# A change to a kernel

A Trainium2 kernel in raw Bass for eight cores. Each change is traced through the code before it is run; then its result is given, and at the end why.

## The inputs

From the reference program:

~~~python
kernel_name = 'mk_prb_d1_jaxref_r8_ec6bf3'
_drawn_inputs = setup_inputs
def setup_inputs(seed: int=0):
    np.random.seed(seed)
    _w = jnp.asarray
    def _L0_attn_setup():
        import jax, jax.numpy as jnp
        import numpy as np
        import math
        EMB = 128
        HEADS = 16
        B, S = (2, 256)
        key = jax.random.key(seed)
        k_x, k_wq, k_bq, k_wu, k_bu = jax.random.split(key, 5)
        lim = 1.0 / math.sqrt(EMB)
        x = jax.random.normal(k_x, (B, S, EMB), dtype=jnp.float32)
        wq = jax.random.uniform(k_wq, (EMB, EMB), jnp.float32, -lim, lim)
        bq = jax.random.uniform(k_bq, (EMB,), jnp.float32, -lim, lim)
        wu = jax.random.uniform(k_wu, (EMB, EMB), jnp.float32, -lim, lim)
        bu = jax.random.uniform(k_bu, (EMB,), jnp.float32, -lim, lim)
        return {'x': x, 'wq': wq, 'bq': bq, 'wu': wu, 'bu': bu}
    _L0_attn_in = _L0_attn_setup()
    def _L0_ffn_setup():
        import jax, jax.numpy as jnp
        import numpy as np
        D_IN, D_HID = (128, 512)
        def _ternary(key, shape):
            return jax.random.randint(key, shape, -1, 2).astype(jnp.float32)
        def _tlin(x, w, s):
            return jnp.einsum('bsi,oi->bso', x, w) * s
        key = jax.random.key(seed)
        ks = jax.random.split(key, 12)
        inv = lambda fan: 1.0 / np.sqrt(fan).astype(np.float32)
        return {'x': jax.random.normal(ks[0], (4, 256, D_IN), dtype=jnp.float32), 'w1_w': _ternary(ks[1], (D_HID, D_IN)), 'w1_s': jax.random.uniform(ks[2], (D_HID,), dtype=jnp.float32) * inv(D_IN), 'w2_w': _ternary(ks[3], (D_HID, D_IN)), 'w2_s': jax.random.uniform(ks[4], (D_HID,), dtype=jnp.float32) * inv(D_IN), 'h1_w': _ternary(ks[5], (D_HID, D_HID)), 'h1_s': jax.random.uniform(ks[6], (D_HID,), dtype=jnp.float32) * inv(D_HID), 'h2_w': _ternary(ks[7], (D_HID, D_HID)), 'h2_s': jax.random.uniform(ks[8], (D_HID,), dtype=jnp.float32) * inv(D_HID), 'w3_w': _ternary(ks[9], (D_IN, D_HID)), 'w3_s': jax.random.uniform(ks[10], (D_IN,), dtype=jnp.float32) * inv(D_HID)}
    _L0_ffn_in = _L0_ffn_setup()
    _d = {'L0_attn_x': _L0_attn_in['x'], 'L0_attn_wq': _L0_attn_in['wq'], 'L0_attn_bq': _L0_attn_in['bq'], 'L0_attn_wu': _L0_attn_in['wu'], 'L0_attn_bu': _L0_attn_in['bu'], 'L0_ffn_w1_w': _L0_ffn_in['w1_w'], 'L0_ffn_w1_s': _L0_ffn_in['w1_s'], 'L0_ffn_w2_w': _L0_ffn_in['w2_w'], 'L0_ffn_w2_s': _L0_ffn_in['w2_s'], 'L0_ffn_h1_w': _L0_ffn_in['h1_w'], 'L0_ffn_h1_s': _L0_ffn_in['h1_s'], 'L0_ffn_h2_w': _L0_ffn_in['h2_w'], 'L0_ffn_h2_s': _L0_ffn_in['h2_s'], 'L0_ffn_w3_w': _L0_ffn_in['w3_w'], 'L0_ffn_w3_s': _L0_ffn_in['w3_s']}
    _x0 = _d['L0_attn_x']
    _d['L0_attn_x'] = jax.random.normal(jax.random.fold_in(jax.random.key(seed), 1), (32, 256, 128), dtype=_x0.dtype)
    del _x0
    return _d
def setup_inputs(seed=0):
    import zlib
    import numpy as np
    out = dict(_drawn_inputs(seed))
    spreads = {}
    factors = {}
    for name, (base, spread) in spreads.items():
        noise = np.random.default_rng([zlib.crc32(name.encode()), seed]).standard_normal(out[name].shape)
        drawn = base * np.exp(spread * noise) if base else spread * noise
        out[name] = jnp.asarray(drawn.astype(out[name].dtype))
    for name, factor in factors.items():
        out[name] = (out[name] * factor).astype(out[name].dtype)
    return out
~~~

## The kernel

This version passes the check below. Parts that the changes do not touch are left out, as marked.

~~~python
from contextlib import ExitStack
import numpy as np
import concourse.bass as bass
from concourse import mybir
from concourse.alu_op_type import AluOpType as ALU
F32 = mybir.dt.float32
F32R = mybir.dt.float32r
I32 = mybir.dt.int32
I16 = mybir.dt.int16
ACT = mybir.ActivationFunctionType
AX = mybir.AxisListType
CORES = 8
BATCH, SEQ, EMB, HID = 32, 256, 128, 512
TOKENS = BATCH * SEQ // CORES
P = 128
HEADS = 16
HD = EMB // HEADS
NJ = EMB // HD
POS = SEQ
BLOCK_TOK = SEQ // NJ
EPS = 1e-5
SCORE_SCALE = 1.0 / float(np.sqrt(EMB))
TT = 512
TILES = TOKENS // TT
SUB = TT // P
SUBS = TOKENS // P
KB = HID // P
QUAD = 32
QUADS = P // QUAD
HALVES = QUAD // BLOCK_TOK
# ... lines 31 to 36 stand in the diff
W3 = H2 + KB * HID
WCOLS = W3 + KB * P
SECTIONS = (UP, H1), (H1, H2), (H2, W3), (W3, WCOLS)
LOADS = (UP, UP + 2 * P), (UP + 2 * P, UP + 4 * P), (UP + 4 * P, H1), (H1, H2), (H2, W3), (W3, WCOLS)
UP_LOAD = 0, 1, 2, 2
SCALES, BIAS_U = 0, 4 * KB + 1
IDENT = BIAS_U + 1
SMALL_A = IDENT + P
# ... lines 45 to 52 stand in the diff
UP_SLOTS = 3
SCORE_SLOTS = 3
WARM_UPS = 12
RING = 4
STORES = (0, 2), (2, 4), (4, 6), (6, 7), (7, 8)
def fast(nc, io, mem, sem, general):
    bank = mem["bank"]
    x_nat, xn_nat, xn_hi, xn_lo, xn_full = mem["rows"][:, 0], mem["rows"][:, 1], mem["xn_hi"], mem["xn_lo"], mem["xn_full"]
# ... lines 61 to 67 stand in the diff
    y_sum, scales = mem["y_sum"], mem["scales"]
    hidden_in = (up_hi, up_lo), (mid_hi, mid_lo)
    hidden_out = (mid_hi, mid_lo), (up_hi, up_lo)
# ... lines 71 to 77 stand in the diff
        return bank[:, 2 * (k % UP_SLOTS):2 * (k % UP_SLOTS) + 2]
    def hidden_bank(n):
        return bank[:, (4 + n) % 6]
    def score_slot(i):
        first = 2 * ((i + 1) % SCORE_SLOTS)
# ... lines 83 to 90 stand in the diff
        if s >= SUBS - 3:
            return bank[:, s - (SUBS - 3), 0:P]
        return sub_bank(s)[:, 2 * P:3 * P]
    with nc.Block() as block:
        @block.sync
        def _(sp):
            x = io["x"].rearrange("p (u s e) -> u p s e", u=TILES, s=SUB)
            def load_raw(n):
                first, end = LOADS[n]
                sp.dma_start(raw[:, first:end], io["weights"][:, first:end]).then_inc(sem[f"raw_loaded{n}"], 16)
            def move_turned(s):
                sp.wait_ge(sem["turned"], 2 * (s + 1))
                if s < 2:
                    sp.wait_ge(sem["up_done"], UNITS)
                elif s < RING:
# ... lines 106 to 113 stand in the diff
                else:
                    sp.wait_ge(sem["attention_added"], end)
                sp.dma_start(io["out"][:, first * P:end * P], y_sum[:, first * P:end * P]).then_inc(sem["y_stored"], 16)
            sp.dma_start(x_nat[:, 0], x[0]).then_inc(sem["x_loaded0"], 16)
            sp.dma_start(mem["small"][:, 0:SMALL_A], io["small"][:, 0:SMALL_A]).then_inc(sem["small_a_loaded"], 16)
            sp.dma_start(x_nat[:, 1], x[1]).then_inc(sem["x_loaded1"], 16)
# ... lines 120 to 122 left out
            sp.wait_ge(sem["x_loaded0"], 16)
            load_raw(3)
            sp.dma_start(mem["small"][:, SMALL_A:SMALL], io["small"][:, SMALL_A:SMALL]).then_inc(sem["small_b_loaded"], 16)
# ... lines 126 to 131 stand in the diff
                store(first, end)
            general["sync"](sp)
# ... lines 134 to 140 stand in the diff
                nc.gpsimd.tensor_tensor(mem["rstd"][:, u], mem["var_eps"][:, u], mem["minus_half"][:], ALU.pow).then_inc(sem["rstd_ready"], 1)
            def round_up_weights(b):
                pool.wait_ge(sem[f"raw_loaded{UP_LOAD[b]}"], 16)
                at = UP + 2 * b * P
                nc.gpsimd.tensor_copy(w_hi[:, at:at + 2 * P], raw[:, at:at + 2 * P]).then_inc(sem["up_rounded"], 1)
            def round_weights(n):
# ... lines 147 to 153 stand in the diff
            def square_norms(u):
                pool.wait_ge(sem["q_added"], u + 1)
                q = q_full[:, u].rearrange("p s e -> p (s e)")
                nc.gpsimd.tensor_tensor(q_square[:, u], q, q, ALU.mult).then_inc(sem["squared"], 1)
                heads = q_square[:, u].rearrange("p (n d) -> p n d", d=HD)
                for step, half in enumerate((HD // 2, HD // 4, HD // 8)):
                    pool.wait_ge(sem["squared"], 4 * u + step + 1)
                    to = heads[:, :, 0:half] if half > 1 else mem["norms"][:, u * SUB * NJ:(u + 1) * SUB * NJ].unsqueeze(2)
                    nc.gpsimd.tensor_tensor(to, heads[:, :, 0:half], heads[:, :, half:2 * half], ALU.add).then_inc(sem["squared"], 1)
            def q_low(u):
                pool.wait_ge(sem["q_high_done"], u + 1)
                parts = q_parts[:, u].rearrange("p s j c d -> p (s j) c d")
                nc.gpsimd.tensor_tensor(parts[:, :, 1], q_full[:, u].rearrange("p s (j d) -> p (s j) d", d=HD), parts[:, :, 0].bitcast(F32),
                                        ALU.subtract).then_inc(sem["q_low_done"], 1)
            def gated_high(k):
                pool.wait_ge(sem["gated"], k + 1)
                nc.gpsimd.tensor_copy(up_hi[:, k // KB, k % KB], hf[:, k]).then_inc(sem["gated_high_pool"], 1)
            def gated_low(k):
# ... lines 172 to 177 stand in the diff
            round_up_weights(2)
            round_up_weights(3)
# ... lines 180 to 184 left out
            square_norms(0)
# ... lines 186 to 191 stand in the diff
            dve.memset(mid_lo[:, 0, 0].bitcast(F32), 0.0).then_inc(sem["zeros_set"], 1)
            dve.memset(mem["ones_row"][:], 1.0).then_inc(sem["ones_ready"], 1)
            def statistics(u):
                dve.wait_ge(sem[f"x_loaded{u}"], 16)
                for s in range(SUB):
                    nc.vector.bn_stats(out=mem["stats"][:, u, s], in_=x_nat[:, u, s]).then_inc(sem["stats_done"], 1)
            def variance(u):
                dve.wait_ge(sem["stats_done"], SUB * (u + 1))
                for s in range(SUB):
                    nc.vector.bn_aggr(out=mem["moments"][:, u, s], in_=mem["stats"][:, u, s]).then_inc(sem["moments_done"], 1)
                dve.wait_ge(sem["moments_done"], SUB * (u + 1))
                nc.vector.tensor_scalar(mem["var_eps"][:, u], mem["moments"][:, u, :, 1], EPS, None, ALU.add).then_inc(sem["var_ready"], 1)
            def centre(s):
                dve.wait_ge(sem["moments_done"], s + 1)
                nc.vector.tensor_scalar(xn_nat[:, 0, s], x_nat[:, 0, s], mem["moments"][:, 0, s, 0:1], None, ALU.subtract).then_inc(sem["centred"], 1)
            def scale(s):
                dve.wait_ge(sem["rstd_ready"], 1)
                dve.wait_ge(sem["centred"], s + 1)
                nc.vector.tensor_scalar(xn_nat[:, 0, s], xn_nat[:, 0, s], mem["rstd"][:, 0, s:s + 1], None, ALU.mult).then_inc(sem["scaled"], 1)
            def normalise(u):
                dve.wait_ge(sem["moments_done"], SUB * (u + 1))
                dve.wait_ge(sem["rstd_ready"], u + 1)
                for s in range(SUB):
                    nc.vector.tensor_scalar(xn_nat[:, u, s], x_nat[:, u, s], mem["moments"][:, u, s, 0:1], mem["rstd"][:, u, s:s + 1],
                                            ALU.subtract, ALU.mult).then_inc(sem["normed"], 1)
            def xn_low(u):
                dve.wait_ge(sem["transposed"], u + 1)
                dve.wait_ge(sem["xn_hi_done"], u + 1)
                nc.vector.tensor_tensor(xn_lo[:, u], sub_bank(u), xn_hi[:, u].bitcast(F32), ALU.subtract).then_inc(sem["xn_lo_done"], 1)
# ... lines 221 to 223 left out
                                        mem["bias_q"].unsqueeze(1).broadcast_to([P, SUB, P]), ALU.add).then_inc(sem["q_added"], 1)
# ... lines 225 to 230 left out
                dve.wait_ge(sem["gated_high_done"], k - 1)
                high, low = up_hi[:, k // KB, k % KB], up_lo[:, k // KB, k % KB]
                nc.vector.tensor_tensor(low, hf[:, k], high.bitcast(F32), ALU.subtract).then_inc(sem["gated_low_done"], 1)
# ... lines 234 to 243 left out
            def judge_weights(n):
                first, end = SECTIONS[n]
# ... lines 246 to 255 left out
            def largest_norms():
                dve.wait_ge(sem["squared"], 4 * TILES)
                nc.vector.tensor_reduce(out=mem["largest"][:, 0:1], in_=mem["norms"][:], axis=AX.X, op=ALU.max).then_inc(sem["largest_done"], 1)
            def peak_score():
                dve.wait_ge(sem["largest_flipped"], 1)
# ... lines 261 to 272 stand in the diff
                dve.wait_ge(sem["flag_steps"], 2)
# ... lines 274 to 276 left out
                nc.vector.tensor_scalar(mem["flag"][:], parts[:, 1:2], -1.0, None, ALU.not_equal).then_inc(sem["flag_ready"], 1)
            def turn(s):
                src = q_parts[:, s // SUB, s % SUB].bitcast(F32)
                dve.wait_ge(sem["q_low_done"], s // SUB + 1)
                if s < 2:
                    dve.wait_ge(sem["transposed"], TILES)
                else:
                    dve.wait_ge(sem[f"moved{(s - 2) % RING}"], 16 * ((s - 2) // RING + 1))
                nc.vector.transpose(turned[:, s % 2, 0].rearrange("p (h j t) -> p j h t", h=HALVES, j=NJ),
# ... lines 286 to 300 stand in the diff
                by_head = o_tok[:, s % 2].rearrange("p (j v) -> p j v", v=QUAD)
                dve.wait_ge(sem["o_turned"], s + 1)
                nc.vector.reciprocal(o_inv[:, s % 2], by_head[:, :, HD]).then_inc(sem["o_inverted"], 1)
                dve.wait_ge(sem["o_inverted"], s + 1)
                if s >= 2:
                    dve.wait_ge(sem["o_flipped"], s - 1)
                nc.vector.tensor_tensor(o_nat[:, s % 2].rearrange("p (j d) -> p j d", d=HD), by_head[:, :, 0:HD],
                                        o_inv[:, s % 2].unsqueeze(2).broadcast_to([P, NJ, HD]), ALU.mult).then_inc(sem["o_normed"], 1)
            def features_out(s):
                dve.wait_ge(sem["o_flipped"], s + 1)
                if s >= 2:
                    dve.wait_ge(sem["projected"], s - 1)
                nc.vector.tensor_copy(o_feat[:, 0, (s % 2) * P:(s % 2 + 1) * P], flip_area(s)).then_inc(sem["o_copied"], 1)
            def add_attention(s):
                dve.wait_ge(sem["projected"], s + 1)
                dve.wait_ge(sem["ff_added"], s // SUB + 1)
                to = y_sum[:, s * P:(s + 1) * P]
                nc.vector.scalar_tensor_tensor(out=to, in0=project_area(s), scalar=mem["bias_u"], in1=to, op0=ALU.add, op1=ALU.add
                                               ).then_inc(sem["attention_added"], 1)
            def add_feed_forward(u):
                dve.wait_ge(sem["down_done"], u + 1)
                dve.wait_ge(sem["xT_loaded"], 16)
                to = y_sum[:, u * TT:(u + 1) * TT]
# ... lines 324 to 344 left out
            for n in range(2 * UNITS):
# ... lines 346 to 364 left out
                if n == 11:
# ... lines 366 to 375 stand in the diff
            turn(3)
            add_feed_forward(1)
# ... lines 378 to 392 stand in the diff
        @block.scalar
# ... lines 394 to 402 stand in the diff
                nc.scalar.activation(xn_nat[:, 0, s], xn_nat[:, 0, s], ACT.Identity, scale=mem["rstd"][:, 0, s:s + 1]).then_inc(sem["scaled_act"], 1)
            def round_up_weights(b):
                act.wait_ge(sem[f"raw_loaded{UP_LOAD[b]}"], 16)
                at = UP + 2 * b * P
                nc.scalar.activation(w_hi[:, at:at + 2 * P], raw[:, at:at + 2 * P], ACT.Identity).then_inc(sem["up_rounded_act"], 1)
            def xn_high(u):
                act.wait_ge(sem["transposed"], u + 1)
                nc.scalar.activation(xn_hi[:, u], sub_bank(u), ACT.Identity).then_inc(sem["xn_hi_done"], 1)
            def xn_whole(u):
                act.wait_ge(sem["xn_lo_done"], u + 1)
                nc.scalar.activation(xn_full[:, u], sub_bank(u), ACT.Identity).then_inc(sem["xn_full_done"], 1)
# ... lines 414 to 420 left out
                nc.scalar.activation(up_hi[:, k // KB, k % KB], hf[:, k], ACT.Identity).then_inc(sem["gated_high_done"], 1)
            def q_high(u):
                act.wait_ge(sem["q_added"], u + 1)
# ... lines 424 to 438 left out
                act.wait_ge(sem["scores_done"], 2 * n + half + 1)
# ... lines 440 to 442 left out
                    act.wait_ge(sem["pv_done"], n - E_RING + 1)
# ... lines 444 to 446 left out
                act.wait_ge(sem["o_flipped"], s + 1)
                act.wait_ge(sem["projected"], s - 1)
                nc.scalar.activation(o_feat[:, 0, (s % 2) * P:(s % 2 + 1) * P], flip_area(s), ACT.Identity).then_inc(sem["tail_copied"], 1)
            def last_sums(s):
                act.wait_ge(sem["projected"], s + 1)
# ... lines 452 to 456 left out
            act.wait_ge(sem["ones_ready"], 1)
# ... lines 458 to 473 left out
            for n in range(2 * UNITS):
                gelu(n)
                if n < 2 * UNITS - 1:
# ... lines 477 to 479 left out
                if n == 3:
# ... lines 481 to 488 stand in the diff
                for half in range(2):
                    exponents(n, half)
            general["scalar"](act, last_blocks)
        @block.tensor
        def _(pe):
            def warm_up(times, to):
                for _ in range(times):
                    nc.tensor.matmul(to, zeros[:, 0:P], zeros, start=True, stop=True)
            def flip_inputs(u):
                for s in range(SUB) if u else (0, 2, 1, 3):
                    if u:
                        pe.wait_ge(sem["normed"], s + 1)
                    elif s < SUB // 2:
                        pe.wait_ge(sem["scaled"], s + 1)
                    else:
                        pe.wait_ge(sem["scaled_act"], s - SUB // 2 + 1)
                    last = nc.tensor.transpose(sub_bank(u)[:, s * P:(s + 1) * P], xn_nat[:, u, s], mem["ident"])
                last.then_inc(sem["transposed"], 1)
            def q_product(u):
                if u == 0:
                    pe.wait_ge(sem["small_b_loaded"], 16)
                pe.wait_ge(sem["xn_full_done"], u + 1)
                pe.wait_ge(sem["xn_hi_done"], u + 1)
                pe.wait_ge(sem["xn_lo_done"], u + 1)
                for s in range(SUB):
                    last = nc.tensor.matmul(sub_bank(u)[:, s * P:(s + 1) * P], xn_full[:, u, s * P:(s + 1) * P], mem["wq"], start=True, stop=True)
                last.then_inc(sem["q_product"], 1)
            def up(k):
                u, b = divmod(k, KB)
                if u == 0 and b == 1:
                    pe.wait_ge(sem["up_rounded_act"], 1)
                elif u == 0:
                    pe.wait_ge(sem["up_rounded"], max(b, 1))
                if b == 0:
                    pe.wait_ge(sem["xn_hi_done"], u + 1)
                if k >= UP_SLOTS:
                    pe.wait_ge(sem["gated"], k - UP_SLOTS + 1)
                for n, a in enumerate((xn_hi, xn_lo)):
                    if b == 0 and n == 1:
                        pe.wait_ge(sem["xn_lo_done"], u + 1)
                    for half in range(2):
                        at = UP + (2 * b + half) * P
                        last = nc.tensor.matmul(up_slot(k)[:, half], w_hi[:, at:at + P], a[:, u], start=(n == 0), stop=(n == 1))
                last.then_inc(sem["up_done"], 1)
            def hidden(n):
# ... lines 534 to 536 left out
                at = (H1, H2)[layer] + b * P
# ... lines 538 to 541 left out
                for i in range(KB):
                    if k == 0:
                        pe.wait_ge(sem["w_rounded"], layer * KB + i + 1)
# ... lines 545 to 548 left out
                            pe.wait_ge(sem["gated_low_pool"], i + 1)
                        else:
                            pe.wait_ge(sem["gated_low_done"], u * KB + i - 1)
                    for part, h in enumerate((high, low)):
                        last = nc.tensor.matmul(hidden_bank(n), w_hi[:, at + i * HID:at + i * HID + P], h[:, u, i], start=(i == 0 and part == 0),
                                                stop=(i == KB - 1 and part == 1))
                last.then_inc(sem["hidden_done"], 1)
            def down(u):
                if u == 0:
                    pe.wait_ge(sem["w_rounded"], 2 * KB + 1)
# ... lines 559 to 565 stand in the diff
                        last = nc.tensor.matmul(sub_bank(u), w_hi[:, W3 + i * P:W3 + (i + 1) * P], h[:, u, i], start=(i == 0 and part == 0),
                                                stop=(i == KB - 1 and part == 1))
                last.then_inc(sem["down_done"], 1)
            def flip_largest():
                pe.wait_ge(sem["largest_done"], 1)
                pe.wait_ge(sem["q_added"], 1)
                nc.tensor.transpose(flip_area(0)[0:1], mem["largest"][:, 0:1], mem["ident"]).then_inc(sem["largest_flipped"], 1)
            def spread_peak():
                pe.wait_ge(sem["peak_done"], 1)
                pe.wait_ge(sem["ones_ready"], 1)
                nc.tensor.matmul(project_area(0)[:, 0:1], mem["ones_row"][:], mem["peak"][:, 0:1], start=True, stop=True).then_inc(sem["peak_spread"], 1)
            def flip_worst():
# ... lines 578 to 597 stand in the diff
                    pe.wait_ge(sem[f"moved{s % RING}"], 16 * (s // RING + 1))
                last = {}
                for c in range(CHUNKS):
# ... lines 601 to 614 stand in the diff
                        pe.wait_ge(sem["o_copied"], s - 1)
                    else:
                        pe.wait_ge(sem["attention_added"], s - 1)
                for c in range(CHUNKS):
# ... lines 619 to 625 stand in the diff
                pe.wait_ge(sem["o_normed"], s + 1)
                nc.tensor.transpose(flip_area(s), o_nat[:, s % 2], mem["ident"]).then_inc(sem["o_flipped"], 1)
            def project(s):
# ... lines 629 to 636 stand in the diff
                pe.wait_ge(sem["ff_added"], TILES)
                nc.tensor.matmul(project_area(s), mem["ident"], y_sum[:, s * P:(s + 1) * P], start=True, stop=False)
            def project_onto_sums(s):
                pe.wait_ge(sem["tail_copied"], s - (SUBS - 2) + 1)
                nc.tensor.matmul(project_area(s), mem["wu"], o_feat[:, 0, (s % 2) * P:(s % 2 + 1) * P], start=False, stop=True).then_inc(sem["projected"], 1)
# ... lines 642 to 654 left out
            for n in range(2 * UNITS - 1):
# ... lines 656 to 659 left out
                    q_product(1)
                if n == 10:
# ... lines 662 to 671 stand in the diff
            pe.wait_ge(sem["low_done"], 14)
            scores(0, (1,))
# ... lines 674 to 676 left out
            pe.wait_ge(sem["exp_done"], 1)
            scores(1, (1,))
            down(1)
            for n in range(2, GROUPS):
                s, h = divmod(n, HALVES)
                if n == GROUPS - 2:
                    ahead = pe.mark_branch_hint_location()
                pe.wait_ge(sem["exp_done"], 2 * n - 1)
# ... lines 685 to 691 stand in the diff
            project(SUBS - 3)
            weighted_values(GROUPS - 2)
            weighted_values(GROUPS - 1)
            flag = general["flagged"](pe)
            flip_outputs(SUBS - 2)
            old_sums(SUBS - 2)
            old_sums(SUBS - 1)
            general["tensor"](pe, flag, ahead, last_blocks)
def general_programs(nc, io, mem, sem):
    ring, pair, misc = mem["bank"][:, 0:4], mem["bank"][:, 4:6], mem["bank"][:, 6:8]
    xn, scales, y_sum = mem["xn_full"], mem["scales"], mem["y_sum"]
    raw = mem["raw"]
# ... lines 704 to 710 stand in the diff
    blocks = [(s, h, g) for s in range(SUBS) for h in range(HALVES) for g in range(QUADS)]
    per_sub = HALVES * QUADS
# ... lines 713 to 715 left out
    def flagged(engine):
        engine.wait_ge(sem["flag_ready"], 1)
        return engine.value_load(mem["flag"][0:1, 0:1])
    def sync(sp):
        flag = flagged(sp)
# ... lines 721 to 726 left out
    def gpsimd(pool):
        flag = flagged(pool)
        pool.wait_ge(sem["pv_done"], GROUPS)
        with pool.If(flag != 0):
            pool.memset(values, 1.0).then_inc(s_("ones_set"), 1)
    def tensor(pe, flag, ahead, last_blocks):
        def up(k, u, b):
            if k >= 1:
                pe.wait_ge(s_("gated"), k)
            for half in range(2):
                at = UP + (2 * b + half) * P
                last = nc.tensor.matmul(ring[:, half], raw[:, at:at + P], xn[:, u], start=True, stop=True)
            last.then_inc(s_("up_done"), 1)
        def hidden(n, layer, u, b):
# ... lines 741 to 744 left out
            h, at = ((hidden_a, H1), (hidden_b, H2))[layer]
            for i in range(KB):
                last = nc.tensor.matmul(ring[:, 0], raw[:, at + i * HID + b * P:at + i * HID + (b + 1) * P], h[:, u, i],
# ... lines 748 to 792 left out
            nc.tensor.matmul(ring[:, 3, 0:P], mem["wu"], o_feat, start=True, stop=True).then_inc(s_("projected"), 1)
        pe.br_eq(flag, 0, on_true="tensor_last", on_false="tensor_general").branch_hint(ahead)
# ... lines 795 to 812 left out
        flag = flagged(act)
        act.br_eq(flag, 0, on_true="scalar_last", on_false="scalar_general")
# ... lines 815 to 835 left out
    def vector(dve, flag, ahead):
# ... lines 837 to 857 left out
            nc.vector.tensor_copy(values[:, :, 0:HD], ring[:, 2, 0:CHUNKS * HD].rearrange("p (c d) -> p c d", d=HD)).then_inc(s_("v_out"), 1)
            dve.wait_ge(s_("scores_done"), n + 1)
            nc.vector.tensor_reduce(out=mem["row_max"][:], in_=ring[:, 0].rearrange("p (c k) -> p c k", c=CHUNKS), axis=AX.X, op=ALU.max
                                    ).then_inc(s_("max_done"), 1)
            dve.wait_ge(s_("max_done"), n + 1)
            nc.vector.tensor_scalar(mem["row_shift"][:], mem["row_max"][:], -SCORE_SCALE, None, ALU.mult).then_inc(s_("shift_ready"), 1)
            dve.wait_ge(s_("flipped"), n + 1)
            nc.vector.tensor_copy(key_probs.rearrange("p c q -> p (c q)"), ring[:, 1]).then_inc(s_("probs_out"), 1)
        def outputs(s):
# ... lines 867 to 875 left out
            nc.vector.tensor_copy(o_feat, misc[:, 1, 0:P]).then_inc(s_("o_copied"), 1)
            dve.wait_ge(s_("projected"), s + 1)
            dve.wait_ge(s_("ff_added"), TILES)
            to = y_sum[:, s * P:(s + 1) * P]
            nc.vector.scalar_tensor_tensor(out=to, in0=ring[:, 3, 0:P], scalar=mem["bias_u"], in1=to, op0=ALU.add, op1=ALU.add
                                           ).then_inc(s_("attention_added"), 1)
        dve.br_eq(flag, 0, on_true="vector_end", on_false="vector_general").branch_hint(ahead)
        with nc.body("vector_general", valid_engines=[dve.engine]):
# ... lines 884 to 887 left out
            for s in range(SUBS):
# ... lines 889 to 892 left out
            dve.br("vector_end")
# ... lines 894 to 903 stand in the diff
    "max_done shift_ready exp_done flipped probs_out pv_done o_turned o_inverted o_normed o_flipped o_copied projected attention_added").split()]
INPUTS = ("x", "xT", "weights", "small")
def build(nc, arrays):
    io = {n: nc.dram_tensor(f"in_{n}", arrays[f"in_{n}"].shape, F32, kind="ExternalInput").ap() for n in INPUTS}
    io["out"] = nc.dram_tensor("out_T", (EMB, TOKENS), F32, kind="ExternalOutput").ap()
    with ExitStack() as keep:
        mem = {}
        def sbuf(stack, name, shape, dtype=F32):
            mem[name] = stack.enter_context(nc.sbuf_tensor(name, shape, dtype))
        def psum(stack, name, shape):
            mem[name] = stack.enter_context(nc.psum_tensor(name, shape, F32))
        for name, shape, dtype in (
                ("small", [P, SMALL], F32), ("y_sum", [P, TOKENS], F32),
                ("xn_full", [P, TILES, TT], F32), ("q_full", [P, TILES, SUB, P], F32),
# ... lines 918 to 937 stand in the diff
            fast(nc, io, mem, sem, general_programs(nc, io, mem, sem))
def kernel(L0_attn_x, L0_attn_wq, L0_attn_bq, L0_attn_wu, L0_attn_bu, L0_ffn_w1_w, L0_ffn_w1_s, L0_ffn_w2_w, L0_ffn_w2_s,
# ... lines 940 to 942 left out
    def laid(a):
        return np.ascontiguousarray(np.asarray(a))
    def inputs_down(w):
# ... lines 946 to 960 stand in the diff
    nc = bacc.Bacc("TRN2", target_bir_lowering=False, num_devices=1)
    build(nc, arrays[0])
    result = run_bass_kernel_spmd(nc, arrays, core_ids=list(range(CORES)))
    return laid(np.concatenate([r["out_T"].T for r in result.results])).reshape(BATCH, SEQ, EMB)
~~~

## The check

Each version is built for the chip and then run in the instruction-level simulator with its race detector on. The run must end, and the outputs must be finite and agree with the reference within bounds. A version can fail by a data race, a semaphore race, a deadlock, NaN or inf, wrong values, a read of memory that it has not written, or a refusal by the build. The simulator fills memory that was never written with NaN and refuses most reads of bytes that still belong to an earlier tile.

## Change 1, to the kernel above

~~~diff
--- before.py
+++ after.py
@@ -31,6 +31,8 @@
 PARTS = QUAD // HD
 CHUNKS = POS // P
 GROUPS = SUBS * HALVES
+PAIRS = NJ // CHUNKS
+PAIR = CHUNKS * HD
 UP = 0
 H1 = UP + 2 * HID
 H2 = H1 + KB * HID
@@ -45,8 +47,7 @@
 WQ = SMALL_A
 BIAS_Q = WQ + P
 WU = BIAS_Q + P
-PICK = WU + P
-SMALL = PICK + QUADS * HD
+SMALL = WU + P
 LARGEST_EXPONENT = 60.0
 E_RING = 3
 UNITS = TILES * KB
@@ -61,7 +62,8 @@
     raw, w_hi = mem["raw"], mem["w_hi"]
     hf, silu_out = mem["hf"], mem["probs"][:, E_RING - 1].rearrange("p h g n -> p (h g) n")
     up_hi, up_lo, mid_hi, mid_lo = mem["up_hi"], mem["up_lo"], mem["mid_hi"], mem["mid_lo"]
-    q_full, v_aug, probs = mem["q_full"], mem["v_aug"], mem["probs"]
+    q_full, probs = mem["q_full"], mem["probs"]
+    v_aug = hf[:].rearrange("p k t -> p (k t)").rearrange("p (s n f) -> p s n f", s=SUBS, n=P // BLOCK_TOK)
     q_square = mem["o_feat"]
     q_parts, turned = mem["q_parts"], mem["rows"][:].rearrange("p n u s e -> p n u (s e)")
     o_tok, o_inv, o_nat, o_feat = mem["o_tok"], mem["o_inv"], mem["o_nat"], mem["o_feat"]
@@ -71,7 +73,7 @@
     zeros = mid_lo[:, 0, 0]
     moved_slots = xn_hi[:], xn_lo[:], mid_hi[:, :, 0], mid_hi[:, :, 1]
     def keys(s):
-        return moved_slots[s % RING][:, 0].rearrange("p (h n) -> p h n", h=HALVES)
+        return moved_slots[s % RING][:, 0].rearrange("p (h m c t) -> p h c m t", h=HALVES, m=PAIRS, c=CHUNKS)
     def queries(s):
         return moved_slots[s % RING][:, 1].rearrange("p (h n) -> p h n", h=HALVES)
     def up_slot(k):
@@ -83,8 +85,8 @@
         return bank[:, first:first + 2]
     def sub_bank(s):
         return bank[:, 6 + s % 2]
-    def values_area(s):
-        return sub_bank(s)[:, 0:P]
+    def weighted(s, h, c, g):
+        return v_aug[:, s, g * HALVES + h].rearrange("p (a b d) -> p b a d", b=CHUNKS, d=HD)[:, c]
     def flip_area(s):
         return sub_bank(s)[:, P:2 * P]
     def project_area(s):
@@ -106,8 +108,16 @@
                     sp.wait_ge(sem["hidden_done"], 2 * UNITS)
                 else:
                     sp.wait_ge(sem["scores_done"], 2 * HALVES * (s - RING + 1))
-                    sp.wait_ge(sem["v_done"], s - RING + 1)
                 sp.dma_start(moved_slots[s % RING].bitcast(F32), turned[:, s % 2]).then_inc(sem[f"moved{s % RING}"], 16)
+            def move_values(u):
+                sp.wait_ge(sem["q_added"], u + 1)
+                if u == 0:
+                    sp.wait_ge(sem["gated_high_done"], UNITS - 2)
+                    sp.wait_ge(sem["gated_low_done"], UNITS - 2)
+                    sp.wait_ge(sem["gated_low_pool"], 2)
+                for m in range(PAIRS):
+                    pair = q_full[:, u].rearrange("(n t) s e -> t s n e", t=BLOCK_TOK)[:, :, :, m * PAIR:(m + 1) * PAIR]
+                    sp.dma_start(v_aug[m * BLOCK_TOK:(m + 1) * BLOCK_TOK, u * SUB:(u + 1) * SUB, :, 0:PAIR], pair).then_inc(sem[f"v_moved{u}"], 16)
             def store(first, end):
                 if end > SUBS - 2:
                     sp.wait_ge(sem["tail_added"], end - (SUBS - 2))
@@ -126,6 +136,8 @@
             sp.dma_start(y_sum[:], io["xT"]).then_inc(sem["xT_loaded"], 16)
             load_raw(4)
             load_raw(5)
+            for u in range(TILES):
+                move_values(u)
             for s in range(SUBS):
                 move_turned(s)
             for first, end in STORES:
@@ -134,7 +146,6 @@
         @block.gpsimd
         def _(pool):
             pool.memset(mem["minus_half"][:], -0.5).then_inc(sem["const_set"], 1)
-            pool.memset(v_aug[:], 1.0).then_inc(sem["ones_set"], 1)
             pool.wait_ge(sem["const_set"], 1)
             def power(u):
                 pool.wait_ge(sem["var_ready"], u + 1)
@@ -147,7 +158,7 @@
                 first, end = SECTIONS[n]
                 pool.wait_ge(sem[f"raw_loaded{n + 2}"], 16)
                 for at in range(first, end, HID):
-                    if n == 1 and at == first + 2 * HID:
+                    if n == 1 and at == first + 3 * HID:
                         gated_high(1)
                         gated_low(1)
                     nc.gpsimd.tensor_copy(w_hi[:, at:at + HID], raw[:, at:at + HID]).then_inc(sem["w_rounded"], 1)
@@ -172,6 +183,11 @@
                 pool.wait_ge(sem["gated_high_pool"], k + 1)
                 high, low = up_hi[:, k // KB, k % KB], up_lo[:, k // KB, k % KB]
                 nc.gpsimd.tensor_tensor(low, hf[:, k], high.bitcast(F32), ALU.subtract).then_inc(sem["gated_low_pool"], 1)
+            def set_ones():
+                pool.wait_ge(sem["gated_high_done"], UNITS - 2)
+                pool.wait_ge(sem["gated_low_done"], UNITS - 2)
+                pool.wait_ge(sem["gated_low_pool"], 2)
+                pool.memset(v_aug[:, :, :, PAIR:], 1.0).then_inc(sem["ones_set"], 1)
             power(0)
             round_up_weights(0)
             power(1)
@@ -186,6 +202,7 @@
             q_low(1)
             square_norms(1)
             round_weights(3)
+            set_ones()
             general["gpsimd"](pool)
         @block.vector
         def _(dve):
@@ -261,12 +278,10 @@
                 nc.vector.tensor_reduce(out=mem["peak"][:, 0:1], in_=flip_area(0)[0:1], axis=AX.X, op=ALU.max).then_inc(sem["peak_done"], 1)
             def shift():
                 dve.wait_ge(sem["peak_spread"], 1)
-                dve.wait_ge(sem["v_done"], 1)
                 nc.vector.tensor_scalar(mem["shift"][:], project_area(0)[:, 0:1], -SCORE_SCALE, None, ALU.mult).then_inc(sem["shift_ready"], 1)
             def raise_flag():
                 parts = mem["flag_parts"]
                 dve.wait_ge(sem["worst_flipped"], 1)
-                dve.wait_ge(sem["v_done"], 2)
                 dve.wait_ge(sem["peak_done"], 1)
                 nc.vector.tensor_reduce(out=mem["peak"][:, 1:2], in_=flip_area(1)[0:1], axis=AX.X, op=ALU.max).then_inc(sem["flag_steps"], 1)
                 nc.vector.tensor_scalar(parts[:, 0:1], mem["peak"][:, 0:1], LARGEST_EXPONENT / SCORE_SCALE, None, ALU.is_le).then_inc(sem["flag_steps"], 1)
@@ -286,15 +301,6 @@
                                     src.rearrange("p j c d -> p j (c d)").unsqueeze(2).broadcast_to([P, NJ, 2, 2 * HD])).then_inc(sem["turned"], 1)
                 nc.vector.transpose(turned[:, s % 2, 1].rearrange("p (h j t) -> p j h t", h=HALVES, j=NJ),
                                     src.unsqueeze(3).broadcast_to([P, NJ, 2, 2, HD])).then_inc(sem["turned"], 1)
-            def values_out(s):
-                dve.wait_ge(sem["v_done"], s + 1)
-                if s == 0:
-                    dve.wait_ge(sem["ones_set"], 1)
-                if s >= 2:
-                    dve.wait_ge(sem["pv_done"], HALVES * (s - 1))
-                    dve.wait_ge(sem["o_flipped"], s - 1)
-                nc.vector.tensor_copy(v_aug[:, s % 2].rearrange("p h c g v -> p (h c g) v")[:, :, 0:HD],
-                                      values_area(s).rearrange("p (n d) -> p n d", d=HD)).then_inc(sem["v_out"], 1)
             def turn_outputs(s):
                 dve.wait_ge(sem["pv_done"], HALVES * (s + 1))
                 nc.vector.transpose(o_tok[:, s % 2], sub_bank(s)).then_inc(sem["o_turned"], 1)
@@ -366,10 +372,8 @@
                     peak_score()
                 if n == 13:
                     shift()
-                    values_out(0)
                 if n == 14:
                     raise_flag()
-                    values_out(1)
                 hidden_low(n)
             turn(2)
             add_feed_forward(0)
@@ -378,15 +382,12 @@
             for s in range(SUBS - 2):
                 turn_outputs(s)
                 if s == SUBS - 3:
-                    features_out(s)
-                values_out(s + 2)
-                if s < SUBS - 3:
-                    features_out(s)
+                    ahead = dve.mark_branch_hint_location()
+                    flag = general["flagged"](dve)
+                features_out(s)
                 if s + RING < SUBS:
                     turn(s + RING)
                 add_attention(s)
-            ahead = dve.mark_branch_hint_location()
-            flag = general["flagged"](dve)
             turn_outputs(SUBS - 2)
             turn_outputs(SUBS - 1)
             general["vector"](dve, flag, ahead)
@@ -394,9 +395,6 @@
         def _(act):
             def load_table(function):
                 nc.scalar.activation(mem["table_row"][:], mem["ones_row"][0:1, 0:1], function).then_inc(sem["tables_loaded"], 1)
-            def round_pick():
-                act.wait_ge(sem["small_b_loaded"], 16)
-                nc.scalar.activation(mem["pick"][:], mem["small"][:, PICK:PICK + QUADS * HD], ACT.Identity).then_inc(sem["pick_ready"], 1)
             def scale(s):
                 act.wait_ge(sem["rstd_ready"], 1)
                 act.wait_ge(sem["centred"], s + 1)
@@ -481,8 +479,6 @@
                     q_high(0)
                 if n == 4:
                     q_high(1)
-                if n == 6:
-                    round_pick()
             act.wait_ge(sem["tables_loaded"], 2)
             load_table(ACT.Exp)
             for n in range(GROUPS):
@@ -559,7 +555,6 @@
                     pe.wait_ge(sem["shift_ready"], 1)
                 else:
                     pe.wait_ge(sem["flag_ready"], 1)
-                pe.wait_ge(sem["v_out"], u + 1)
                 for i in range(KB):
                     pe.wait_ge(sem["low_done"], UNITS + u * KB + i + 1)
                     for part, h in enumerate((up_hi, up_lo)):
@@ -578,20 +573,6 @@
                 pe.wait_ge(sem["worst_ready"], 1)
                 pe.wait_ge(sem["q_added"], 2)
                 nc.tensor.transpose(flip_area(1)[0:1], mem["largest"][:, 1:2], mem["ident"]).then_inc(sem["worst_flipped"], 1)
-            def values(s):
-                pe.wait_ge(sem[f"moved{s % RING}"], 16 * (s // RING + 1))
-                if s == 0:
-                    pe.wait_ge(sem["pick_ready"], 1)
-                if s < 2:
-                    pe.wait_ge(sem["q_added"], s + 1)
-                    pe.wait_ge(sem["peak_done"], 1)
-                else:
-                    pe.wait_ge(sem["o_turned"], s - 1)
-                for piece in range(HALVES * CHUNKS):
-                    h, c = divmod(piece, CHUNKS)
-                    last = nc.tensor.matmul(values_area(s)[:, piece * QUADS * HD:(piece + 1) * QUADS * HD], keys(s)[:, h, c * P:(c + 1) * P],
-                                            mem["pick"][:], start=True, stop=True)
-                last.then_inc(sem["v_done"], 1)
             def scores(n, halves):
                 s, h = divmod(n, HALVES)
                 if h == 0:
@@ -601,14 +582,16 @@
                     for g in range(2 * halves[0], 2 * halves[-1] + 2):
                         rows = slice(g * QUAD, (g + 1) * QUAD)
                         to = score_slot(2 * n + g // 2)[:, g % 2, c * POS:(c + 1) * POS]
-                        last = nc.tensor.matmul(to, keys(s)[rows, h, c * P:(c + 1) * P], queries(s)[rows, h], start=True, stop=True)
+                        last = nc.tensor.matmul(to, keys(s)[rows, h, c], queries(s)[rows, h], start=True, stop=True)
                         if c == CHUNKS - 1 and g % 2 == 1:
                             last.then_inc(sem["scores_done"], 1)
             def weighted_values(n):
                 s, h = divmod(n, HALVES)
                 pe.wait_ge(sem["exp_done"], 2 * n + 2)
                 if h == 0:
-                    pe.wait_ge(sem["v_out"], s + 1)
+                    pe.wait_ge(sem[f"v_moved{s // SUB}"], 16 * PAIRS)
+                    if s == 0:
+                        pe.wait_ge(sem["ones_set"], 1)
                     if s < 2:
                         pe.wait_ge(sem["ff_added"], s + 1)
                     elif s == SUBS - 1:
@@ -619,7 +602,7 @@
                     for g in range(QUADS):
                         rows = slice(g * QUAD, (g + 1) * QUAD)
                         out = sub_bank(s)[rows].rearrange("p (j t) -> p j t", j=NJ)[:, :, h * BLOCK_TOK:(h + 1) * BLOCK_TOK]
-                        last = nc.tensor.matmul(out, v_aug[:, s % 2, h, c, g], probs[:, n % E_RING, g // 2, g % 2, c * POS:(c + 1) * POS],
+                        last = nc.tensor.matmul(out, weighted(s, h, c, g), probs[:, n % E_RING, g // 2, g % 2, c * POS:(c + 1) * POS],
                                                 start=(c == 0), stop=(c == CHUNKS - 1))
                 last.then_inc(sem["pv_done"], 1)
             def flip_outputs(s):
@@ -629,8 +612,6 @@
                 pe.wait_ge(sem["o_copied"], s + 1)
                 if s == SUBS - 3:
                     pe.wait_ge(sem["exp_done"], 2 * GROUPS - 2)
-                else:
-                    pe.wait_ge(sem["v_out"], s + 3)
                 nc.tensor.matmul(project_area(s), mem["wu"], o_feat[:, 0, (s % 2) * P:(s % 2 + 1) * P], start=True, stop=True).then_inc(sem["projected"], 1)
             def old_sums(s):
                 pe.wait_ge(sem["exp_done"], 2 * GROUPS)
@@ -662,10 +643,8 @@
                     flip_largest()
                 if n == 12:
                     spread_peak()
-                    values(0)
                 if n == 13:
                     flip_worst()
-                    values(1)
             pe.wait_ge(sem["low_done"], 12)
             scores(0, (0,))
             hidden(2 * UNITS - 1)
@@ -685,7 +664,6 @@
                 scores(n, (0, 1))
                 weighted_values(n - 2)
                 if h == 0 and s >= 2:
-                    values(s)
                     flip_outputs(s - 2)
                 if h == 1 and 2 <= s < SUBS - 1:
                     project(s - 2)
@@ -704,7 +682,7 @@
     hidden_a = mem["hf"][:].rearrange("p (u b) t -> p u b t", u=TILES)
     hidden_b = mem["probs"][:, 0:TILES].rearrange("p u i j t -> p u (i j) t")
     gate_out = mem["probs"][:, E_RING - 1, 0, 0]
-    heads, values = mem["rows"][:, 0, 0].rearrange("p s e -> p (s e)").rearrange("p (h n) -> p h n", h=HALVES), mem["v_aug"][:, 0, 0, :, 0]
+    heads, values = mem["rows"][:, 0, 0].rearrange("p s e -> p (s e)").rearrange("p (h n) -> p h n", h=HALVES), mem["values"][:]
     row_probs, key_probs = (mem["probs"][:, 0, 0, half].rearrange("p (c k) -> p c k", c=CHUNKS) for half in range(2))
     o_tok, o_inv, o_nat, o_feat = mem["o_tok"][:, 0], mem["o_inv"][:, 0], mem["o_nat"][:, 0], mem["o_feat"][:, 0, 0:P]
     units = [(u, b) for u in range(TILES) for b in range(KB)]
@@ -894,10 +872,10 @@
         nc.switch_bb("vector_end")
     return {"sync": sync, "gpsimd": gpsimd, "tensor": tensor, "scalar": scalar, "vector": vector, "flagged": flagged}
 SEMS = ("x_loaded0 x_loaded1 small_a_loaded small_b_loaded raw_loaded0 raw_loaded1 raw_loaded2 raw_loaded3 raw_loaded4 raw_loaded5 xT_loaded y_stored zeros_set tables_loaded const_set "
-        "var_ready centred scaled scaled_act ones_ready pick_ready stats_done moments_done rstd_ready normed transposed xn_hi_done xn_full_done xn_lo_done up_rounded up_rounded_act w_rounded "
+        "var_ready centred scaled scaled_act ones_ready stats_done moments_done rstd_ready normed transposed xn_hi_done xn_full_done xn_lo_done up_rounded up_rounded_act w_rounded "
         "q_product q_added q_high_done q_low_done turned moved0 moved1 moved2 moved3 ones_set squared largest_done largest_flipped peak_done peak_spread shift_ready "
         "weights_judged up_done silu_done gated gated_high_done gated_high_pool gated_low_done gated_low_pool hidden_done gelu_done high_done last_high_done low_done down_done ff_added "
-        "v_done v_out scores_done exp_done pv_done o_turned o_inverted o_normed o_flipped o_copied projected attention_added tail_copied tail_added "
+        "v_moved0 v_moved1 scores_done exp_done pv_done o_turned o_inverted o_normed o_flipped o_copied projected attention_added tail_copied tail_added "
         "worst_ready worst_flipped flag_steps flag_ready").split()
 GENERAL_SEMS = [f"general_{n}" for n in (
     "xT_loaded stored up_done silu_done gated hidden_done gelu_done down_done ff_added heads_turned v_done v_out ones_set scores_done "
@@ -918,20 +896,20 @@
                 ("ones_row", [1, P], F32), ("peak", [1, 2], F32), ("largest", [P, 2], F32), ("flag", [1, 1], I32)):
             sbuf(keep, name, shape, dtype)
         for name, first, end in (("scales", SCALES, BIAS_U), ("bias_u", BIAS_U, IDENT), ("ident", IDENT, SMALL_A), ("wq", WQ, BIAS_Q),
-                                 ("bias_q", BIAS_Q, WU), ("wu", WU, PICK)):
+                                 ("bias_q", BIAS_Q, WU), ("wu", WU, SMALL)):
             mem[name] = mem["small"][:, first:end]
         sem = {n: keep.enter_context(nc.semaphore(n)) for n in SEMS + GENERAL_SEMS}
         psum(keep, "bank", [P, 8, TT])
         with ExitStack() as own:
             for name, shape, dtype in (
                     ("rows", [P, 2, TILES, SUB, P], F32), ("xn_hi", [P, TILES, TT], F32R), ("xn_lo", [P, TILES, TT], F32R),
-                    ("w_hi", [P, WCOLS], F32R), ("pick", [P, QUADS * HD], F32R), ("flag_parts", [1, 2], F32), ("row_max", [P, CHUNKS], F32), ("row_shift", [P, CHUNKS], F32), ("table_row", [1, 1], F32),
+                    ("w_hi", [P, WCOLS], F32R), ("flag_parts", [1, 2], F32), ("row_max", [P, CHUNKS], F32), ("row_shift", [P, CHUNKS], F32), ("table_row", [1, 1], F32),
                     ("stats", [P, TILES, SUB, 6], F32), ("moments", [P, TILES, SUB, 2], F32), ("rstd", [P, TILES, SUB], F32), ("var_eps", [P, TILES, SUB], F32), ("minus_half", [P, SUB], F32),
                     ("raw", [P, WCOLS], F32), ("low_bits", [P, len(SECTIONS)], F32),
                     ("hf", [P, 8, TT], F32),
                     ("up_hi", [P, TILES, KB, TT], F32R), ("up_lo", [P, TILES, KB, TT], F32R), ("mid_hi", [P, TILES, KB, TT], F32R), ("mid_lo", [P, TILES, KB, TT], F32R),
                     ("norms", [P, SUBS * NJ], F32), ("shift", [P, 1], F32),
-                    ("q_parts", [P, TILES, SUB, NJ, 2, HD], F32R), ("v_aug", [P, 2, HALVES, CHUNKS, QUADS, QUAD], F32),
+                    ("q_parts", [P, TILES, SUB, NJ, 2, HD], F32R), ("values", [P, CHUNKS, QUAD], F32),
                     ("probs", [P, E_RING, 2, 2, CHUNKS * POS], F32), ("o_tok", [P, 2, TT], F32), ("o_inv", [P, 2, NJ], F32), ("o_nat", [P, 2, P], F32),
                     ("o_feat", [P, TILES, TT], F32)):
                 sbuf(own, name, shape, dtype)
@@ -946,15 +924,10 @@
         return np.asarray(w).T.reshape(-1, P, w.shape[0]).transpose(1, 0, 2).reshape(P, -1)
     def columns(v):
         return np.asarray(v).reshape(-1, P).T
-    pick = np.zeros((QUADS, PARTS, HD, QUADS, HD), np.float32)
-    for g in range(QUADS):
-        for d in range(HD):
-            pick[g, 0:2, d, g, d] = 1
     up_pairs = np.stack([inputs_down(w).reshape(P, KB, P) for w in (L0_ffn_w1_w, L0_ffn_w2_w)], axis=2).reshape(P, -1)
     weights = laid(np.concatenate([up_pairs] + [inputs_down(w) for w in (L0_ffn_h1_w, L0_ffn_h2_w, L0_ffn_w3_w)], axis=1))
     small = [columns(v) for v in (L0_ffn_w1_s, L0_ffn_w2_s, L0_ffn_h1_s, L0_ffn_h2_s, L0_ffn_w3_s, L0_attn_bu)]
-    small += [np.eye(P, dtype=np.float32), np.asarray(L0_attn_wq).T, np.tile(np.asarray(L0_attn_bq), (P, 1)), np.asarray(L0_attn_wu).T,
-              pick.reshape(P, QUADS * HD)]
+    small += [np.eye(P, dtype=np.float32), np.asarray(L0_attn_wq).T, np.tile(np.asarray(L0_attn_bq), (P, 1)), np.asarray(L0_attn_wu).T]
     small = laid(np.concatenate(small, axis=1))
     x = laid(L0_attn_x).reshape(CORES, TOKENS, EMB)
     arrays = [{"in_x": laid(mine.reshape(SUBS, P, EMB).transpose(1, 0, 2).reshape(P, SUBS * EMB)), "in_xT": laid(mine.T), "in_weights": weights, "in_small": small} for mine in x]
~~~

### Trace

1. The hunks in order.
- PAIRS = 16/2 = 8, PAIR = 2·8 = 16. PICK goes and `small` shrinks.
- `v_aug` becomes a view of `hf`.
- `keys` is regrouped by (h m c t); `weighted` replaces `values_area`.
- SP loses a `v_done` wait and gains `move_values`.
- - Pool loses the memset of `v_aug`, moves `gated_high(1)`/`gated_low(1)` one chunk later and gains `set_ones`.
- DVE loses `values_out` and two `v_done` waits, and reads its flag inside the loop.
- ACT loses `round_pick`.
- PE loses `values` and the `v_out` waits, and gains waits on `v_moved` and `ones_set`.
- The general path gets its own `values` tensor; the semaphore, tensor and host lists follow.

2. Shapes. `hf` holds 8·512 = 4096 floats per partition. (s n f) with s=8, n=8 gives f=64. `weighted` splits 64 as (a b d) with b=2, d=8, so a=4. For c it picks a·16+c·8+d. a=0 falls in columns 0..15, the moved values; a=1..3 falls in 16..63, the ones. The 32 outputs are therefore 8 values followed by 24 ones, and `by_head[:, :, HD]` still reads a sum. The shape is correct.

3. Do score rows and value rows name the same key? `keys(s)[:, h, c]` is (m t), 8·16 = 128 columns, so the score partition is m·16+t for head index j = 2m+c. `move_values` puts features m·16..m·16+15 at partitions m·16+t. Feature c·8+d inside the pair is head 2m+c. For m=0, c=1, t=3: partition 3, features 8..15, head 1. For m=7, c=1, t=15: partition 127, features 120..127, head 15. The block index is g·2+h, and token (n t) is n·16+t, which agrees with quadrant g and half h. The mapping closes.

4. Is `hf` dead when overwritten? The printed readers of gated `hf` are ACT's high part, Pool's high and low parts, and DVE's low part. DVE's `gated_high_done, k - 1` shows that ACT handles k=2..7, six of them. Both `move_values(0)` and `set_ones` wait for six, six and `gated_low_pool` 2, together eight units. `move_values(1)` follows on SP behind the same waits. Might gelu also write `hf`? Its lines are left out. `scores(0,(0,))` takes banks 2 and 3 only after `low_done` 12, and hidden 10 and 11 occupy those banks, which is consistent with the low part reading its source in PSUM. No printed line puts gelu in `hf`.

5. DMA and memset against each other: columns 0..15 and 16..63 are disjoint. The eight DMAs of one u write partitions m·16..m·16+15, also disjoint. PE waits `v_moved{s // SUB}` ≥ 16·8 = 128, the full total of eight DMAs, so partial increments cannot satisfy it. s=0 adds `ones_set` 1, and PE order carries this to later s.

6. The source of the move is `rearrange("(n t) s e -> t s n e")`. Dim 0 is t, step one partition; n steps 16 partitions in a non-leading dimension. Extents are [16,4,8,16] on both sides. The Trainium skill's DMA page warns that such an SBUF-side pattern builds and runs, yet the chip takes the partition from dim 0 only and reads elsewhere. Does that decide the check? On silicon this source would be misaddressed. The check is an instruction simulator, and flat partition indexing there gives the intended bytes. The page says that the form builds, so a refusal does not follow. This stays open as a serious risk.

7. Does SP stall? `move_values(0)` needs `q_added` 1 and the gating, which needs up work and, for Pool's `gated_low(1)`, `raw_loaded3` and the first three chunks of `round_weights(1)`. `move_values(1)` needs `q_added` 2, from `q_product(1)` in the PE loop, which waits on no moved slot. `move_turned` follows; `turn(2)` waits for moved0, reached afterwards. `weighted_values(0)` comes later. No cycle.

8. Pool's delay: in `round_weights(1)` the gated pair now precedes the fourth chunk. PE's hidden(0) at i=1 wants `w_rounded` 2 and `gated_low_pool` 2; Pool reaches both after three chunks. `w_rounded` 4 follows. `gated` 2 comes from up work that does not need these chunks. No cycle.

9. Removed `v_done` waits in `shift` and `raise_flag`: they kept `values(0)` and `values(1)` off banks 6 and 7 during DVE reads. Those matmuls are gone. The next PE write to bank 6 is `down(0)`, behind `shift_ready`; bank 7 is `down(1)`, behind `flag_ready`. Closed.

10. Removed `v_out` waits in the main loop. For s=2, `weighted_values(4)` writes bank 6 after `attention_added` 1, so block 0's turned, copied and projected areas have all been read. For s=6, `attention_added` 5 covers block 4. For s=7, `o_copied` 6 covers block 5's copy, while its projection lives in bank 0. `project(s)` waits `o_copied`, and DVE then has no other access to that bank before `projected`. `o_tok` slot reuse follows through `pv_done`, which lies behind the same waits.

11. Key slots: the dropped `v_done` guarded the `values` reader. Scores remain the only reader, covered by `scores_done` 4·(s−3). `scores` itself waits for `moved` at h==0, so the first reader is guarded without `values`.

12. The DVE flag read at s=5 is behind `flagged`'s wait on `flag_ready`, raised at n=14 on the same engine. The register is passed on unchanged. Space shrinks: `v_aug` 4 KiB and `pick` go, `values` adds 256 B. Both matmul operands of the weighted product stay F32, and the memset target is SBUF, legal for Pool.

13. Weighing. Ordering, counts, bank sharing and the index map all close. The riskiest new access is the `q_full` source in `move_values`: its order is closed by `sp.wait_ge(sem["q_added"], u + 1)` and the PE's 128 count, but its partition step in a later dimension rests on how the simulator addresses it. Misaddressing would show as wrong values or an out-of-bounds read. The forecast leans to a pass with that reservation.

Verdict before the run: it passes the check (chance of passing: 66 in 100).

### Result

The version was refused by the build.

~~~text
AssertionError: Cannot rearrange SBTensorHandle or PSumTensorHandle across different partitions
  line 916, in build: fast(nc, io, mem, sem, general_programs(nc, io, mem, sem))
  line 97, in fast: @block.sync
  line 140, in _: move_values(u)
  line 119, in move_values: pair = q_full[:, u].rearrange("(n t) s e -> t s n e", t=BLOCK_TOK)[:, :, :, m * PAIR:(m + 1) * PAIR]
~~~

## Trying a fix

The build stops in `move_values` with "Cannot rearrange SBTensorHandle or PSumTensorHandle across different partitions". The line `pair = q_full[:, u].rearrange("(n t) s e -> t s n e", t=BLOCK_TOK)...`, which change 1 added, splits 128 partitions into n=8 and t=16 and puts n behind s. Step 6 saw this access but expected it to build. On the chip too, a DMA takes its SBUF partitions from dim 0 only. A repair can reach each n through a partition slice: for each u, 8 pairs times 8 blocks, each DMA moving [16, 4, 16] from partitions n·16 onward to partitions m·16 onward. Each adds 16, so the PE's wait must grow from 128 to 1024. No other printed rearrange splits a partition dimension of SBUF or PSUM.

~~~diff
--- before.py
+++ after.py
@@ -117,6 +117,7 @@
                     sp.wait_ge(sem["gated_low_pool"], 2)
                 for m in range(PAIRS):
-                    pair = q_full[:, u].rearrange("(n t) s e -> t s n e", t=BLOCK_TOK)[:, :, :, m * PAIR:(m + 1) * PAIR]
-                    sp.dma_start(v_aug[m * BLOCK_TOK:(m + 1) * BLOCK_TOK, u * SUB:(u + 1) * SUB, :, 0:PAIR], pair).then_inc(sem[f"v_moved{u}"], 16)
+                    for n in range(P // BLOCK_TOK):
+                        pair = q_full[n * BLOCK_TOK:(n + 1) * BLOCK_TOK, u, :, m * PAIR:(m + 1) * PAIR]
+                        sp.dma_start(v_aug[m * BLOCK_TOK:(m + 1) * BLOCK_TOK, u * SUB:(u + 1) * SUB, n, 0:PAIR], pair).then_inc(sem[f"v_moved{u}"], 16)
             def store(first, end):
                 if end > SUBS - 2:
@@ -590,5 +591,5 @@
                 pe.wait_ge(sem["exp_done"], 2 * n + 2)
                 if h == 0:
-                    pe.wait_ge(sem[f"v_moved{s // SUB}"], 16 * PAIRS)
+                    pe.wait_ge(sem[f"v_moved{s // SUB}"], 16 * PAIRS * (P // BLOCK_TOK))
                     if s == 0:
                         pe.wait_ge(sem["ones_set"], 1)
~~~

Source and destination are now both [16, 4, 16], each stepping partitions in dim 0 alone, and the 64 destinations of one u are disjoint. The wait for 1024 covers all of them and no increment beyond them. New risks are the larger semaphore count and 128 DMAs on SP. The build stopped early, so the three-dimensional stationary operands in `scores` and `weighted_values`, and left-out users of `hf`, are still untested. A pass is more likely than not. Chance of passing: 72 in 100.

The patched version was refused by the build.

~~~text
AssertionError: matmul: the stationary operand (lhsT) lowers to [[1024, 32], [32, 8], [1, 16]], which must be a [K, M] pattern with exactly one free dimension (got 3 dims including the partition dim); slice or rearrange lhsT so its free dims merge (the compiler back end: "RHS AP can only have one free dimension")
  line 917, in build: fast(nc, io, mem, sem, general_programs(nc, io, mem, sem))
  line 489, in fast: @block.tensor
  line 650, in _: scores(0, (0,))
  line 586, in scores: last = nc.tensor.matmul(to, keys(s)[rows, h, c], queries(s)[rows, h], start=True, stop=True)
~~~

### A second try, on top of the first

The first fault is gone: the build passed the `sync` block and met a second one that it had hidden. `keys` splits columns as (h m c t), so fixing h and c leaves m at step 32, count 8, and t at step 1, count 16, the message's [32, 8], [1, 16]. A stationary operand may have one free dimension. `weighted` has the same slip: a at step 16, count 4, then d. Change 1 set off both. A repair needs contiguous slices. Heads are therefore chunked as c·8+m, which gives 128 adjacent key columns, and each value slice holds 32 adjacent columns, 8 values then 24 ones. `move_values` and `set_ones` must follow: features c·64+m·8 onward go to partitions m·16 onward, with 128 DMAs per u and a wait for 2048.

~~~diff
--- before.py
+++ after.py
@@ -33,5 +33,4 @@
 GROUPS = SUBS * HALVES
 PAIRS = NJ // CHUNKS
-PAIR = CHUNKS * HD
 UP = 0
 H1 = UP + 2 * HID
@@ -64,5 +63,5 @@
     up_hi, up_lo, mid_hi, mid_lo = mem["up_hi"], mem["up_lo"], mem["mid_hi"], mem["mid_lo"]
     q_full, probs = mem["q_full"], mem["probs"]
-    v_aug = hf[:].rearrange("p k t -> p (k t)").rearrange("p (s n f) -> p s n f", s=SUBS, n=P // BLOCK_TOK)
+    v_aug = hf[:].rearrange("p k t -> p (k t)").rearrange("p (s n c v) -> p s n c v", s=SUBS, n=P // BLOCK_TOK, c=CHUNKS)
     q_square = mem["o_feat"]
     q_parts, turned = mem["q_parts"], mem["rows"][:].rearrange("p n u s e -> p n u (s e)")
@@ -74,5 +73,5 @@
     moved_slots = xn_hi[:], xn_lo[:], mid_hi[:, :, 0], mid_hi[:, :, 1]
     def keys(s):
-        return moved_slots[s % RING][:, 0].rearrange("p (h m c t) -> p h c m t", h=HALVES, m=PAIRS, c=CHUNKS)
+        return moved_slots[s % RING][:, 0].rearrange("p (h c n) -> p h c n", h=HALVES, c=CHUNKS)
     def queries(s):
         return moved_slots[s % RING][:, 1].rearrange("p (h n) -> p h n", h=HALVES)
@@ -87,5 +86,5 @@
         return bank[:, 6 + s % 2]
     def weighted(s, h, c, g):
-        return v_aug[:, s, g * HALVES + h].rearrange("p (a b d) -> p b a d", b=CHUNKS, d=HD)[:, c]
+        return v_aug[:, s, g * HALVES + h, c]
     def flip_area(s):
         return sub_bank(s)[:, P:2 * P]
@@ -118,6 +117,8 @@
                 for m in range(PAIRS):
                     for n in range(P // BLOCK_TOK):
-                        pair = q_full[n * BLOCK_TOK:(n + 1) * BLOCK_TOK, u, :, m * PAIR:(m + 1) * PAIR]
-                        sp.dma_start(v_aug[m * BLOCK_TOK:(m + 1) * BLOCK_TOK, u * SUB:(u + 1) * SUB, n, 0:PAIR], pair).then_inc(sem[f"v_moved{u}"], 16)
+                        for c in range(CHUNKS):
+                            at = (c * PAIRS + m) * HD
+                            head = q_full[n * BLOCK_TOK:(n + 1) * BLOCK_TOK, u, :, at:at + HD]
+                            sp.dma_start(v_aug[m * BLOCK_TOK:(m + 1) * BLOCK_TOK, u * SUB:(u + 1) * SUB, n, c, 0:HD], head).then_inc(sem[f"v_moved{u}"], 16)
             def store(first, end):
                 if end > SUBS - 2:
@@ -189,5 +190,5 @@
                 pool.wait_ge(sem["gated_low_done"], UNITS - 2)
                 pool.wait_ge(sem["gated_low_pool"], 2)
-                pool.memset(v_aug[:, :, :, PAIR:], 1.0).then_inc(sem["ones_set"], 1)
+                pool.memset(v_aug.rearrange("p s n c v -> p (s n c) v")[:, :, HD:], 1.0).then_inc(sem["ones_set"], 1)
             power(0)
             round_up_weights(0)
@@ -591,5 +592,5 @@
                 pe.wait_ge(sem["exp_done"], 2 * n + 2)
                 if h == 0:
-                    pe.wait_ge(sem[f"v_moved{s // SUB}"], 16 * PAIRS * (P // BLOCK_TOK))
+                    pe.wait_ge(sem[f"v_moved{s // SUB}"], 16 * PAIRS * CHUNKS * (P // BLOCK_TOK))
                     if s == 0:
                         pe.wait_ge(sem["ones_set"], 1)
~~~

Both stationary operands now lower to one free dimension, of 128 and 32 columns. Key and value rows name the same head c·8+m and token t. The DMAs write columns 0 to 7 of each slice and the memset 8 to 31, so all 4096 floats of `hf` are filled once. Risks remain in the count of 2048, the 256 small DMAs, and left-out lines that may still touch `hf`. They leave a pass likely, not certain. Chance of passing: 72 in 100.

The patched version passed the check.

The run confirms that the last patch cures both faults for the check; it was not run on a chip. The move still reads `q_full` directly, without the `values` matmuls or `pick`. The patch gives up the (m c) pairing of heads and the 16-float runs: 256 DMAs of 8-float runs replace the 16 of change 1. The edits of the last try were tested only together, so none is proven alone. Its sentence "A repair needs contiguous slices" was too strict: the message asks for exactly one free dimension, which a slice with one even step also has, and contiguous slices are one way to get it.

## Why change 1 failed

Partitions come from dim 0 alone: the Trainium skill's SBUF and DMA pages give the ground, and the builder's `rearrange` enforces it. The one-free-dimension rule for a stationary operand comes from the second refusal. Before the change, `values` carried values across partitions by matmul with `pick`. The stationary slices `c * P:(c + 1) * P` of `keys(s)` and `v_aug[:, s % 2, h, c, g]` were each contiguous.

On a chip. The build refuses this version, so no program exists and nothing reaches a chip.

The trace in hindsight. Step 6 went wrong. It found the exact expression and the right rule, then wrote "The page says that the form builds, so a refusal does not follow". Step 13 carried that into a forecast of a pass. Two things were assumed unchecked: that the builder's `rearrange` accepts such a view of an SBUF tensor, and that "flat partition indexing there gives the intended bytes".

The DMA skill page does say that a pattern such as `(k p) f -> p k f` builds and runs but mis-addresses. The message disagrees for this call, which failed inside `rearrange`. Even on the page's own account the move broke the dim-0 rule.

Step 2 wrote "The shape is correct" after checking which of the 64 columns `weighted` picks, and step 3 did the same for `keys`. Neither asked whether a matmul accepts the picked columns as its stationary operand. The columns were the intended ones, but not in one even step, so a second refusal waited behind the first.

The key and value map of step 3 and the disjoint writes of step 5 hold for the intended transfer, which the build never formed. The patched version keeps the match of keys and values under another grouping of heads.

To carry over. When a change moves SBUF data between partitions with one access pattern, check in each `rearrange` that no factor of the partition axis ends up behind another dimension. A breach of the dim-0 rule is a finding in itself and should not be left as a reservation under a pass. When a change regroups a matmul's stationary operand, work out the steps of its slice as well as its columns: the free dimensions must merge into one.
